# A change to a kernel

A Trainium2 kernel in raw Bass. Each change is traced through the code before it is run; then its result is given, and at the end why.

## The inputs

From the reference program:

~~~python
kernel_name = 'mk_adaln_d2_jaxref_r8_912b45'
~~~

The reference program's inputs, by name, type and shape:

~~~text
L0_attn_x: float32 [2, 2048, 128]
L0_attn_Wq: float32 [128, 128]
L0_attn_Wk: float32 [128, 128]
L0_attn_Wv: float32 [128, 128]
L0_ffn_w_gate: float32 [352, 128]
L0_ffn_w_up: float32 [352, 128]
L0_ffn_w_down: float32 [128, 352]
L0_c: float32 [2, 128]
L0_wmod: float32 [128, 768]
L1_attn_qk: float32 [128, 128]
L1_attn_ov: float32 [128, 128]
L1_ffn_gate_w: float32 [8, 128]
L1_ffn_lb_bias: float32 [8]
L1_ffn_expert_gate_w: float32 [8, 64, 128]
L1_ffn_expert_up_w: float32 [8, 64, 128]
L1_ffn_expert_down_w: float32 [8, 128, 64]
L1_ffn_shared_gate_w: float32 [128, 128]
L1_ffn_shared_up_w: float32 [128, 128]
L1_ffn_shared_down_w: float32 [128, 128]
L1_c: float32 [2, 128]
L1_wmod: float32 [128, 768]
~~~

## The kernel

This version passes the check below. Parts that the changes do not touch are left out, as marked.

~~~python
from contextlib import ExitStack
import concourse.bass as bass
import numpy as np
from concourse import mybir
P = 128
BATCH, SEQ, D = 2, 2048, 128
TILES = SEQ // P
GROUP = 4
GROUPS = TILES // GROUP
BANK = 512
INNER = 352
BLOCK = 16
EXPERTS, EI, SI = 8, 64, 128
PAIRS = EXPERTS // 2
UNITS = PAIRS + 1
# ... lines 16 to 19 left out
ROUND = 1.5 * 2.0 ** 22
TIES_DOWN = 1.0 - 2.0 ** -22
EXPONENT = 0x7F800000
ODD = V_W = P + 1
ALU = mybir.AluOpType
ACT = mybir.ActivationFunctionType
AX = mybir.AxisListType
F32, BF16, I32 = mybir.dt.float32, mybir.dt.bfloat16, mybir.dt.int32
F32R = mybir.dt.float32r
def score_chunks(layer, i):
    w = (i + 1) * P
    chunks = [(c, min(BANK, w - c)) for c in range(0, w, BANK)]
    if layer == 0 and i < TILES - 1:
# ... lines 33 to 42 stand in the diff
        for i in range(TILES):
            out[layer, i] = total
            total += lists(layer, i)
    return out, total
SCORES_BEFORE, SCORES = before(lambda l, i: len(score_chunks(l, i)))
TURNS_BEFORE, TURNS = before(lambda l, i: len(turn_chunks(l, i)))
SLOTS = 2 * TILES
FFN_LAG, DOWN_LAG = 6, 8
def group_at(slot, first):
    g, off = divmod(slot - first, GROUP)
    return g if off == 0 and 0 <= g < GROUPS else None
def early_group(slot, first):
    g, off = divmod(slot - first, 2)
    return g if off == 0 and 1 <= g < GROUPS else None
def input_turns(slot):
    firsts = (("fp4_in", FFN_LAG), ("norm2", DOWN_LAG + GROUP + 1), ("norm3", TILES + GROUP + 2))
    turns = [(kind, group_at(slot, first)) for kind, first in firsts if group_at(slot, first) is not None]
    if slot == NEXT_SLOT:
        turns.append(("next", 0))
    return turns if early_group(slot, K0_SLOT) is None else [("norm0", early_group(slot, K0_SLOT))] + turns
K0_SLOT, Q0_SLOT, V0_SLOT = -2, -1, 0
NEXT_SLOT = SLOTS - GROUP
# ... lines 65 to 73 left out
def turn_order():
    order = []
    for s in range(SLOTS):
        order += input_turns(s)
        for c in range(len(turn_chunks(*divmod(s, TILES)))):
            order.append(("probs", s, c))
            if c == 0 and ffn_tile(s, DOWN_LAG) is not None:
                order.append(("hq", s - DOWN_LAG))
    return order + [("norm3", GROUPS - 1)]
TURN_AT = {key: n + 1 for n, key in enumerate(turn_order())}
IN_TURN = len(TURN_AT)
XN_ORDER = []
for _s in range(SLOTS + 2):
    for _kind, _slot in (("norm2", NORM2_SLOT + 1), ("norm3", NORM3_SLOT + 2)):
        if group_at(_s, _slot) is not None:
            XN_ORDER.append((_kind, group_at(_s, _slot)))
XN_AT = {key: n for n, key in enumerate(XN_ORDER)}
Q_READY = 3 * GROUPS
# ... lines 92 to 98 stand in the diff
    with ctx:
        def sb(name, shape, dt=F32):
            return ctx.enter_context(nc.sbuf_tensor(name, shape, dt))
        def sem(name):
            return ctx.enter_context(nc.semaphore(name))
        x_sb = sb("x_sb", [P, BATCH * TILES, P])
        rope_cos = sb("rope_cos", [P, SEQ])
        rope_sin = sb("rope_sin", [P, SEQ])
# ... lines 107 to 113 stand in the diff
        fp4_s = sb("fp4_s", [P, 3, FP4_BLOCKS])
        ov_raw = sb("ov_raw", [P, P])
        wqT, wqrT, wkT, wkrT = (sb(n, [P, P]) for n in ("wqT", "wqrT", "wkT", "wkrT"))
        wv_g = sb("wv_g", [P, BATCH, P])
        qk_sb = sb("qk_sb", [P, P])
# ... lines 119 to 129 left out
        ident = sb("ident", [P, P])
        ident_b = sb("ident_b", [P, P], BF16)
        ones = sb("ones", [P, P])
        mask0 = sb("mask0", [P, P + 2], BF16)
        mask1 = sb("mask1", [P, P], BF16)
# ... lines 135 to 146 left out
        mod_now = sb("mod_now", [P, len(COLUMNS)])
        hT = sb("hT", [P, SEQ])
        hT_all = sb("hT_all", [P, BATCH * SEQ])
        fp4_raw, fp4_abs = hT_all[:, 0:FP4_W], hT_all[:, FP4_W:2 * FP4_W]
        q_parts, k_parts, h_parts = ([sb(f"{n}_high", [P, SEQ], F32R), sb(f"{n}_low", [P, SEQ], F32R)]
# ... lines 152 to 157 stand in the diff
        fp4_d = probs[:, 1, 0:BATCH * INNER].rearrange("p (b n) -> p b n", b=BATCH)
        silu_cb = probsT[:, 0, :].rearrange("p (n d) -> p n d", d=P)
        wmod_sb = hT_all[:, 2 * FP4_W:2 * FP4_W + 12 * P].rearrange("p (l n) -> p l n", l=2)
        up_t, low_t = hT[:, 2 * BANK:3 * BANK], hT[:, 3 * BANK:4 * BANK]
        row_max = sb("row_max", [P, 2, GROUP])
# ... lines 163 to 165 left out
        qa = sb("qa", [P, BANK])
        qp = sb("qp", [P, BANK])
        ha = sb("ha", [P, INNER])
        hp = sb("hp", [P, INNER])
        qs = sb("qs", [P, 3, BANK // BLOCK])
# ... lines 171 to 182 left out
        unselT = v_sb[:].rearrange("p t n -> p (t n)")[:, 0:SEQ].bitcast(BF16)
# ... lines 184 to 187 left out
        moe_s, moe_y = (probs[:, 0, n * 2 * BANK:(n + 1) * 2 * BANK].rearrange("p (k n) -> p k n", n=BANK)
                        for n in range(2))
        moe_h = probs[:, 1, :].rearrange("p (k n) -> p k n", n=BANK)
        moe_h_parts = [t[:].rearrange("p (k n) -> p k n", n=BANK) for t in k_parts]
        moe_in = q_parts[0][:].rearrange("p (k part n) -> p k part n", part=2, n=BANK)
        moe_w = [t[:, 0:3 * UNITS * P] for t in h_parts]
        DOWN_AT = 2 * UNITS * P
        ps = ctx.enter_context(nc.psum_tensor("ps", [P, 8 * BANK], F32))
        def bank(n, a=0, b=BANK, rows=P):
            return ps[0:rows, n * BANK + a:n * BANK + b]
        TURN, OUT_AT, GATE, UP = 4, 5, 6, 7
        DOWN = slice(2 * P, 3 * P)
# ... lines 200 to 211 left out
        zeroed = sem("zeroed")
# ... lines 213 to 222 left out
        v_proj_ready = sem("v_proj_ready")
        roped = sem("roped")
        q_ready = sem("q_ready")
        q_high = sem("q_high")
        keys_ready = sem("keys_ready")
# ... lines 228 to 233 stand in the diff
        exp_done = sem("exp_done")
        turned = sem("turned")
        copied = sem("copied")
        tanh_ready = sem("tanh_ready")
        var_ready = [sem(f"var_ready_{k}") for k in range(3)]
# ... lines 239 to 245 left out
        x_attn = sem("x_attn")
# ... lines 247 to 280 left out
        def fp4_rows(name):
            return [fp4_q[0:rows, fp4_at[name] + k * P:fp4_at[name] + (k + 1) * P] for k, rows in enumerate(K_SIZE)]
        blocks = lambda t: t.rearrange("p (k e) -> p k e", e=BLOCK)
        fp4_wide = lambda k: fp4_s[:, k, :].unsqueeze(2).to_broadcast([P, FP4_BLOCKS, BLOCK])
        SETUP_T = [[raw[:, RAW_AT["wq"], :], raw[:, RAW_AT["wk"], :], raw[0:EXPERTS, RAW_AT["gate_w"], :]],
                   [wv_s[:, b, :] for b in range(BATCH)],
                   fp4_rows("g"), fp4_rows("u")] + \
            [[fp4_d[:, b, k * P:k * P + rows] for k, rows in enumerate(K_SIZE)] for b in range(BATCH)]
        block = ctx.enter_context(nc.Block())
        @block.sync
        def _(sp):
            for l, c in enumerate((c0, c1)):
                sp.dma_start(raw[2 * l:2 * l + 2, RAW_AT["c"], :], c).then_inc(c_loaded, 16)
            for l, w in enumerate((wmod0, wmod1)):
                sp.dma_start(wmod_sb[:, l, :], w).then_inc(c_loaded, 16)
            for name, w in (("wq", wq), ("wk", wk), ("wv", wv)):
                sp.dma_start(raw[:, RAW_AT[name], :], w).then_inc(attn_w_loaded, 16)
            sp.dma_start(raw[0:EXPERTS, RAW_AT["gate_w"], :], gate_w).then_inc(attn_w_loaded, 16)
            def load_x(b, t, n, loaded):
                sp.dma_start(x_sb[:, b * TILES + t:b * TILES + t + n, :], x_view[:, b, t:t + n]).then_inc(loaded, 16)
            def load_rope(a, z, loaded):
                sp.dma_start(rope_cos[:, a:z], cos[:, a:z]).then_inc(loaded, 16)
                sp.dma_start(rope_sin[:, a:z], sin[:, a:z]).then_inc(loaded, 16)
            load_x(0, 0, TILES // 2, x_first_loaded)
            whole = INNER // P
            for name, w in (("g", w_gate), ("u", w_up)):
                at = fp4_at[name]
                sp.dma_start(fp4_raw[:, at:at + whole * P].rearrange("p (k h) -> p k h", h=P),
                             w[0:whole * P, :].rearrange("(k p) h -> p k h", p=P)).then_inc(fp4_w_loaded, 16)
                sp.dma_start(fp4_raw[0:INNER - whole * P, at + whole * P:at + (whole + 1) * P],
                             w[whole * P:, :]).then_inc(fp4_w_loaded, 16)
            sp.dma_start(fp4_raw[:, fp4_at["d"]:], w_down).then_inc(fp4_w_loaded, 16)
            load_rope(0, BANK, rope_first_loaded)
            load_x(0, TILES // 2, TILES // 2, x_loaded)
            sp.dma_start(qk_sb[:], qk).then_inc(layer1_w_loaded, 16)
            sp.dma_start(ov_raw[:], ov).then_inc(layer1_w_loaded, 16)
# ... lines 317 to 322 stand in the diff
                if n < 2:
                    sp.dma_start(moe_raw[:, at + 1:at + UNITS, :],
                                 pairs.rearrange("(q a) i h -> (a i) q h", a=2)).then_inc(moe_w_loaded, 16)
                else:
                    sp.dma_start(moe_raw[:, at + 1:at + UNITS, :].rearrange("h q (a i) -> h (q a) i", a=2),
                                 pairs.rearrange("e h i -> h e i")).then_inc(moe_w_loaded, 16)
            with sp.Fori(0, BATCH) as b:
                for g in range(GROUPS):
                    sp.wait_ge(out_ready, b * GROUPS + g + 1)
                    sp.dma_start(out_view[:, bass.ds(b * TILES + g * GROUP, GROUP), :],
                                 x_sb[:, bass.ds(b * TILES + g * GROUP, GROUP), :]).then_inc(out_stored, 16)
            sp.wait_ge(out_stored, 16 * BATCH * GROUPS)
        @block.gpsimd
        def _(pool):
            pool.memset(ident[:], 0.0).then_inc(zeroed, 1)
            for name in ("g", "u"):
                at = fp4_at[name] + (K_TILES - 1) * P
                pool.wait_ge(zeroed, 1 + (name == "u"))
                pool.memset(fp4_raw[K_SIZE[-1]:P, at:at + P], 0.0).then_inc(zeroed, 1)
            pool.wait_ge(zeroed, 3)
            pool.memset(mask0[:], 0.0).then_inc(zeroed, 1)
            pool.memset(mask1[:], 0.0).then_inc(zeroed, 1)
            pool.memset(half[:], -0.5).then_inc(zeroed, 1)
            pool.memset(ones[:], 1.0).then_inc(zeroed, 1)
            pool.memset(v_sb[:, :, P:V_W], 1.0).then_inc(zeroed, 1)
            pool.memset(unpick[:], 0.0).then_inc(zeroed, 1)
            pool.iota(priority[:], pattern=[[-1, EXPERTS]], base=EXPERTS, channel_multiplier=0,
                      allow_small_or_imprecise_dtypes=True).then_inc(zeroed, 1)
            pool.wait_ge(zeroed, 10)
            pool.affine_select(out=ident[:], in_=ident[:], compare_op=ALU.not_equal, fill=1.0, base=0,
                               pattern=[[-1, P]], channel_multiplier=1).then_inc(consts, 1)
            pool.affine_select(out=mask0[:], in_=mask0[:], compare_op=ALU.is_ge, fill=-BIG, base=1,
                               pattern=[[-1, P + 2]], channel_multiplier=1).then_inc(consts, 1)
            pool.affine_select(out=mask1[:], in_=mask1[:], compare_op=ALU.is_ge, fill=-BIG, base=0,
                               pattern=[[-1, P]], channel_multiplier=1).then_inc(consts, 1)
            uv = unpick[:].rearrange("p q (a i) -> p q a i", a=2)
            pool.affine_select(out=uv, in_=uv, compare_op=ALU.not_equal, fill=-BIG, base=0,
# ... lines 360 to 365 stand in the diff
            rsqrt_at(2, 1)
            rsqrt_at(2, 2)
            pool.wait_ge(fp4_scaled, 1)
            pool.tensor_tensor(fp4_q, fp4_q, fp4_abs, ALU.add).then_inc(fp4_rounded, 1)
            pool.wait_ge(fp4_rounded, 1)
            pool.tensor_tensor(fp4_q, fp4_q, fp4_abs, ALU.subtract).then_inc(fp4_rounded, 1)
            pool.wait_ge(fp4_rounded, 2)
            pool.tensor_tensor(blocks(fp4_q), blocks(fp4_q), fp4_wide(1), ALU.mult).then_inc(fp4_rounded, 1)
            with pool.Fori(0, BATCH) as b:
                def rsqrt(kind, n):
                    rsqrt_at(kind, b * NORM_GROUPS[kind] + n + 1)
                def modulate_1(g):
# ... lines 378 to 380 left out
                    pool.tensor_tensor(h, h, row(1), ALU.mult).then_inc(h_step, 1)
                    pool.wait_ge(h_step, b * 2 * GROUPS + 2 * g + 1)
                    pool.tensor_tensor(h, h, row(0), ALU.add).then_inc(h_step, 1)
                def hq_scaled(n):
# ... lines 385 to 387 left out
                    pool.tensor_tensor(hq[:, n % 2, :], ha[:], hp[:], ALU.add).then_inc(hq_step, 1)
# ... lines 389 to 392 left out
                    pool.tensor_tensor(blocks, blocks, qh[:, 2, :].unsqueeze(2).to_broadcast(
                        [P, INNER // BLOCK, BLOCK]), ALU.mult).then_inc(hq_ready, 1)
                def xq_scaled(g):
# ... lines 396 to 398 left out
                    pool.tensor_tensor(xq[:], qa[:], qp[:], ALU.add).then_inc(xq_step, 1)
# ... lines 400 to 403 left out
                    pool.tensor_tensor(blocks, blocks, qs[:, 2, :].unsqueeze(2).to_broadcast(
                        [P, GROUP * P // BLOCK, BLOCK]), ALU.mult).then_inc(xq_ready, 1)
                def rope_sum(g, which):
                    total = rope_t[:, 2 * which, :]
                    pool.wait_ge(roped, b * 4 * GROUPS + 4 * g + 2 * which + 2)
                    pool.tensor_tensor(total, total, rope_t[:, 2 * which + 1, :], ALU.add).then_inc(rope_summed, 1)
                def rope_low(g, which):
                    high, low = (t[:, g * BANK:(g + 1) * BANK] for t in (k_parts, q_parts)[which])
                    pool.wait_ge(rope_high, b * ROPE_SUMS + 2 * (g - 1) + which + 1)
                    pool.tensor_tensor(low, rope_t[:, 2 * which, :], high.bitcast(F32), ALU.subtract).then_inc(q_ready, 1)
                def keys_low(g):
                    cols = slice(g * BANK, (g + 1) * BANK)
                    pool.wait_ge(copied, b * IN_TURN + TURN_AT["norm2", g] + 1)
                    pool.tensor_tensor(h_parts[1][:, cols], hT[:, cols], h_parts[0][:, cols].bitcast(F32),
                                       ALU.subtract).then_inc(keys_ready, 1)
                for s in range(SLOTS):
                    at = lambda first: group_at(s, first)
# ... lines 421 to 449 left out
        def _(pe):
            pe.wait_ge(consts, 5)
            pe.wait_ge(c_loaded, 64)
            pe.transpose(bank(TURN, 0, 2 * BATCH), raw[0:2 * BATCH, RAW_AT["c"], :],
                         ident[0:2 * BATCH, 0:2 * BATCH]).then_inc(setup_pe, 1)
            pe.wait_ge(setup_act, 1)
            for n, (l, chunk) in enumerate(COLUMNS):
                mm = pe.matmul(bank(3, 2 * n, 2 * n + 2), wmod_sb[:, l, chunk * P:(chunk + 1) * P],
                               silu_c[:, 2 * l:2 * l + 2], start=True, stop=True)
            mm.then_inc(setup_pe, 1)
# ... lines 460 to 462 left out
            for b in range(BATCH):
                mm = pe.matmul(bank(2, b * P, (b + 1) * P), silu_cb[:, 2 + b, :], wmod_sb[:, 1, 2 * P:3 * P],
                               start=True, stop=True)
            mm.then_inc(setup_pe, 1)
            def turn_normed(g):
                for t in range(GROUP):
                    mm = pe.transpose(bank(TURN, t * P, (t + 1) * P), xn[:, g, t * P:(t + 1) * P], ident[:])
                mm.then_inc(turned, 1)
            def project_0(g, which):
                for dst, w in zip((GATE, UP), ((wkT, wkrT), (wqT, wqrT))[which]):
                    pe.matmul(bank(dst), w[:], hT[:, g * BANK:(g + 1) * BANK], start=True, stop=True).then_inc(proj_ready, 1)
            pe.wait_ge(attn_w_loaded, 16 * 4)
            for n, group in enumerate(SETUP_T):
                if n == 2:
# ... lines 477 to 479 left out
                    pe.wait_ge(copied, 1)
# ... lines 481 to 492 left out
                for k, src in enumerate(group):
                    mm = pe.transpose(bank(TURN + n % GROUP, k * P, k * P + src.shape[0], src.shape[1]), src,
                                      ident[0:src.shape[0], 0:src.shape[0]])
                mm.then_inc(setup_pe, 1)
            pe.wait_ge(setup_act, 1 + len(SETUP_T))
            def score_products(s, c):
                layer, i = divmod(s, TILES)
                keys = (k_parts, h_parts)[layer]
                start, width = score_chunks(layer, i)[c]
                last = c == len(score_chunks(layer, i)) - 1
                full = width // P * P
                tile = slice(i * P, (i + 1) * P)
                def products(cols, stop):
                    passes = ((0, 0), (0, 1), (1, 0))
                    for n, (q, k) in enumerate(passes):
# ... lines 508 to 521 stand in the diff
                    mm = pe.matmul(bank(UP, t * P, (t + 1) * P), hT[:, (g * GROUP + t) * P:(g * GROUP + t + 1) * P],
                                   weights[:, bass.ds(batch, 1), :].rearrange("p a n -> p (a n)"),
                                   start=True, stop=True)
                mm.then_inc(v_proj_ready, 1)
            def first_values_and_scores(b, batch):
                pe.wait_ge(roped, (b + 1) * 4 * GROUPS + 4)
# ... lines 528 to 532 left out
            with pe.Fori(0, BATCH) as b:
                def bank_free(key):
                    pe.wait_ge(copied, b * IN_TURN + TURN_AT[key])
                def out_of_bank(key):
                    pe.wait_ge(copied, b * IN_TURN + TURN_AT[key] + 1)
                def turn_group(key):
                    kind, g = key
                    if kind == "fp4_in":
                        pe.wait_ge(xq_ready, b * GROUPS + g + 1)
                        bank_free(key)
                        for t in range(GROUP):
                            mm = pe.transpose(bank(TURN, t * P, (t + 1) * P), xq[:, t * P:(t + 1) * P], ident[:])
                        mm.then_inc(turned, 1)
# ... lines 546 to 554 left out
                def project_0_in(s):
                    k, q, v = (early_group(s, first) for first in (K0_SLOT, Q0_SLOT, V0_SLOT))
# ... lines 557 to 561 left out
                    if k is not None:
                        out_of_bank(("norm0", k))
                        pe.wait_ge(v_ready, b * 2 * GROUPS + k)
# ... lines 565 to 577 left out
                def scores(s, c):
                    layer, i = divmod(s, TILES)
                    done = min(c, len(score_chunks(*divmod(s - 1, TILES))) - 1)
                    pe.wait_ge(exp_done, b * SCORES + SCORES_BEFORE[divmod(s - 1, TILES)] + done + 1)
                    if i % GROUP == 0 and c == 0:
                        pe.wait_ge(q_ready, b * Q_READY + (2 * GROUPS + i // GROUP + 1 if layer else 2 * (i // GROUP) + 2))
                        if layer:
                            pe.wait_ge(keys_ready, b * GROUPS + i // GROUP + 1)
                    if layer == 0 and i % GROUP == GROUP - 1 and i + 1 < TILES and c == 0:
                        pe.wait_ge(q_ready, b * Q_READY + 2 * (i // GROUP) + 3)
                    score_products(s, c)
# ... lines 589 to 601 stand in the diff
                        pe.wait_ge(x_attn, b * SLOTS + s)
                    if s > DOWN_LAG:
                        pe.wait_ge(x_ffn, b * TILES + min(s - DOWN_LAG, TILES))
                def values(s, c):
                    layer, i = divmod(s, TILES)
                    out_of_bank(("probs", s, c))
# ... lines 608 to 619 stand in the diff
                    g, t = divmod(n, GROUP)
                    if t == 0:
                        out_of_bank(("fp4_in", g))
                    if n >= 1:
                        pe.wait_ge(gu_used, b * TILES + n)
                    if v1_group(n + FFN_LAG) is not None:
                        pe.wait_ge(v_ready, b * 2 * GROUPS + GROUPS + v1_group(n + FFN_LAG) + 1)
# ... lines 627 to 631 left out
                    if early_group(s, V0_SLOT) is not None:
                        pe.wait_ge(v_ready, b * 2 * GROUPS + early_group(s, V0_SLOT) + 1)
# ... lines 634 to 639 left out
                def turn_hq(n):
                    pe.wait_ge(hq_ready, b * TILES + n + 1)
                    bank_free(("hq", n))
                    for k, size in enumerate(K_SIZE):
                        mm = pe.transpose(bank(TURN, k * P, (k + 1) * P, size),
                                          hq[:, n % 2, k * P:k * P + size], ident[:])
                    mm.then_inc(turned, 1)
                def down(n):
                    out_of_bank(("hq", n))
                    outputs_read(n + DOWN_LAG)
                    for k, size in enumerate(K_SIZE):
                        mm = pe.matmul(bank(OUT_AT, DOWN.start, DOWN.stop), hqT[0:size, k * P:(k + 1) * P],
                                       w_dg[0:size, bass.ds(b, 1), k, :].rearrange("p a n -> p (a n)"),
                                       start=(k == 0), stop=(k == K_TILES - 1))
                    mm.then_inc(down_ready, 1)
                def project_1(s):
# ... lines 656 to 659 left out
                    if g is not None:
                        pe.matmul(bank(GATE), qk_sb[:], hT[:, g * BANK:(g + 1) * BANK],
# ... lines 662 to 666 left out
                def logits(g):
# ... lines 668 to 672 left out
                    if g < 3:
                        pe.wait_ge(v_ready, b * 2 * GROUPS + GROUPS + min(g + 3, GROUPS))
                    for t in range(GROUP):
                        mm = pe.matmul(bank(UP, t * EXPERTS, (t + 1) * EXPERTS), hT_group[:, t * P:(t + 1) * P],
                                       router_T[:], start=True, stop=True)
                    mm.then_inc(logits_ready, 1)
                for s in range(SLOTS):
# ... lines 680 to 706 left out
                pe.wait_ge(v_ready, (b + 1) * 2 * GROUPS + 1)
# ... lines 708 to 710 left out
            pe.wait_ge(copied, BATCH * IN_TURN + 1)
            for n in range(3 * UNITS):
                mm = pe.transpose(bank(4 + n // GROUP, n % GROUP * P, (n % GROUP + 1) * P), moe_raw[:, n, :], ident[:])
            mm.then_inc(moe_w_turned, 1)
            pe.wait_ge(unsel_ready, 1)
            for t in range(BATCH * TILES):
                half_bank = bank(t // 8, (t % 8) * EI, (t % 8 + 1) * EI).bitcast(BF16)
                mm = pe.transpose(half_bank, unsel[:, t, :], ident_b[:])
                if t % TILES == TILES - 1:
                    mm.then_inc(unsel_turned, 1)
# ... lines 721 to 723 left out
            with pe.Fori(0, BATCH) as b:
                def moe_gate_up(n):
                    g, u = divmod(n, UNITS)
                    pair = 2 * (n % 2)
                    if n >= 2:
                        pe.wait_ge(moe_product, b * UNITS * GROUPS + n - 1)
# ... lines 730 to 744 left out
                def moe_out(n):
                    g, u = divmod(n, UNITS)
                    pe.wait_ge(moe_h_ready, b * UNITS * GROUPS + n + 1)
# ... lines 748 to 750 left out
                    three_passes(bank(6), DOWN_AT + u * P, high, low, u == 0, u == UNITS - 1).then_inc(moe_down, 1)
                def turn_y(g):
# ... lines 753 to 755 left out
                    for t in range(GROUP):
                        mm = pe.transpose(bank(TURN + g % 2, t * P, (t + 1) * P), moe_y[:, g % 2, t * P:(t + 1) * P],
                                          ident[:])
                    mm.then_inc(moe_turned, 1)
# ... lines 760 to 772 left out
        def _(act):
            act.wait_ge(setup_pe, 1)
            act.activation(silu_c[:], bank(TURN, 0, 2 * BATCH), ACT.Silu).then_inc(setup_act, 1)
            def turned_group(n):
                act.wait_ge(setup_pe, n + 4)
                return bank(TURN + n % GROUP)
            src = turned_group(0)
            for n, (plain, rot) in enumerate(((wqT, wqrT), (wkT, wkrT))):
                cols = src[:, n * P:(n + 1) * P]
                act.activation(plain[:], cols, ACT.Copy)
                from_pairs, to_pairs = (t.rearrange("p (i two) -> p i two", two=2) for t in (cols, rot[:]))
                act.activation(to_pairs[:, :, 0], from_pairs[:, :, 1], ACT.Copy, scale=-1.0)
                act.activation(to_pairs[:, :, 1], from_pairs[:, :, 0], ACT.Copy)
            act.activation(router_T[:], src[:, 2 * P:2 * P + EXPERTS], ACT.Copy).then_inc(setup_act, 1)
            act.activation(wv_g[:].rearrange("p b n -> p (b n)"), turned_group(1)[:, 0:BATCH * P],
                           ACT.Copy).then_inc(setup_act, 1)
            act.wait_ge(turned, 1)
            act.activation(hT[:, 0:BANK], bank(TURN), ACT.Identity, scale=mod_col[:, 0, 1:2],
                           bias=mod_col[:, 0, 0:1]).then_inc(copied, 1)
            act.wait_ge(fp4_rounded, 3)
            for b in range(BATCH):
                act.activation(fp4_d[:, b, :], fp4_q[:, fp4_at["d"]:], ACT.Copy,
                               scale=mod_col[:, b, GB0:GB0 + 1]).then_inc(fp4_gated, 1)
            for n in range(2):
                act.activation(w_guT[:, n * INNER:(n + 1) * INNER], turned_group(2 + n)[:, 0:INNER],
                               ACT.Copy).then_inc(setup_act, 1)
            for b in range(BATCH):
                src = turned_group(4 + b).rearrange("p (k n) -> p k n", n=P)
                act.activation(w_dg[:, b, 0:K_TILES - 1, :], src[:, 0:K_TILES - 1, :], ACT.Copy)
                act.activation(w_dg[0:K_SIZE[-1], b, K_TILES - 1, :], src[0:K_SIZE[-1], K_TILES - 1, :],
                               ACT.Copy).then_inc(setup_act, 1)
            def put_v_at(g, n):
                act.wait_ge(v_proj_ready, n + 1)
                act.activation(v_sb[:, g * GROUP:(g + 1) * GROUP, 0:P],
                               bank(UP).rearrange("p (t d) -> p t d", d=P), ACT.Copy).then_inc(v_ready, 1)
            def first_exp(b):
                start, width = score_chunks(0, 0)[0]
                act.wait_ge(max_ready, (b + 1) * SLOTS + 1)
                act.activation(probs[:, 0, start:start + width], ps[:, start:start + width], ACT.Exp,
# ... lines 812 to 814 left out
            with act.Fori(0, BATCH) as b:
                def filled(key):
                    act.wait_ge(turned, b * IN_TURN + TURN_AT[key] + 1)
                def copy_group(key):
                    kind, g = key
                    filled(key)
                    if kind == "fp4_in":
                        act.activation(xqT[:], bank(TURN), ACT.Copy).then_inc(copied, 1)
# ... lines 823 to 826 left out
                    cols = slice(g * BANK, (g + 1) * BANK)
                    if kind == "norm2":
                        act.activation(h_parts[0][:, cols], bank(TURN), ACT.Identity, **args)
                    if kind != "norm3":
                        act.activation(hT[:, cols], bank(TURN), ACT.Identity, **args).then_inc(copied, 1)
                        return
                    if g:
# ... lines 834 to 839 stand in the diff
                    if early_group(s, V0_SLOT) is not None:
                        put_v(early_group(s, V0_SLOT), early_group(s, V0_SLOT))
                    if g is not None:
                        act.wait_ge(proj_ready, b * 5 * GROUPS + 4 * GROUPS + g + 1)
                        act.activation(q_parts[0][:, g * BANK:(g + 1) * BANK], bank(GATE), ACT.Copy,
                                       scale=float(D) ** -0.5).then_inc(q_high, 1)
                    if v is not None:
                        put_v(v, GROUPS + v)
                def exp(s, c):
                    start, width = score_chunks(*divmod(s, TILES))[c]
                    if c == 0:
                        act.wait_ge(max_ready, b * SLOTS + s + 1)
                        if s >= 2:
                            last = len(turn_chunks(*divmod(s - 2, TILES))) - 1
                            act.wait_ge(turned, b * IN_TURN + TURN_AT["probs", s - 2, last] + 1)
                    width = min(width, SEQ - start)
                    act.activation(probs[:, s % 2, start:start + width], ps[:, start:start + width], ACT.Exp,
# ... lines 857 to 862 left out
                def copy_hq(n):
                    filled(("hq", n))
                    act.activation(hqT[:, 0:2 * P], bank(TURN, 0, 2 * P), ACT.Copy)
                    act.activation(hqT[0:K_SIZE[2], 2 * P:3 * P], bank(TURN, 2 * P, 3 * P, K_SIZE[2]),
                                   ACT.Copy).then_inc(copied, 1)
                def copy_probs(s, c):
                    layer, i = divmod(s, TILES)
                    n = TURNS_BEFORE[layer, i] + c
                    filled(("probs", s, c))
# ... lines 872 to 885 stand in the diff
                                   ACT.Copy).then_inc(rope_high, 1)
                act.activation(mod_now[:], mod_col[:, bass.ds(b, 1), :].rearrange("p a n -> p (a n)"), ACT.Copy)
                act.activation(mod_next[:], mod_col[:, bass.ds(BATCH - 1 - b, 1), :].rearrange("p a n -> p (a n)"),
                               ACT.Copy).then_inc(setup_act, 1)
                act.wait_ge(setup_act, b + 1 + 1 + len(SETUP_T))
                for s in range(SLOTS):
# ... lines 892 to 916 left out
                act.wait_ge(copied, b * IN_TURN + IN_TURN + 1)
# ... lines 918 to 920 left out
            act.activation(moe_w[0][:, 0:DOWN_AT + P], ps[:, 4 * BANK:4 * BANK + DOWN_AT + P],
                           ACT.Copy).then_inc(moe_w_ready, 1)
            for n in range(BATCH):
                act.wait_ge(unsel_turned, n + 1)
                act.activation(unselT[:, n * SEQ:(n + 1) * SEQ], ps[:, n * SEQ // 2:(n + 1) * SEQ // 2].bitcast(BF16),
                               ACT.Copy).then_inc(unselT_ready, 1)
            with act.Fori(0, BATCH) as b:
                N = UNITS * GROUPS
                def put_y(g):
                    act.wait_ge(moe_down, b * N + (g + 1) * UNITS)
                    if g >= 2:
                        act.wait_ge(moe_turned, b * GROUPS + g - 1)
                    act.activation(moe_y[:, g % 2, :], bank(6), ACT.Copy, scale=gb_now[:, 0:1]).then_inc(moe_y_ready, 1)
# ... lines 934 to 939 left out
                act.activation(gb_now[:], mod_col[:, bass.ds(b, 1), GB1:GB1 + 1].rearrange("p a n -> p (a n)"),
                               ACT.Copy).then_inc(gb_ready, 1)
                act.wait_ge(gb_ready, b + 1)
                for n in range(N):
# ... lines 944 to 948 left out
                    act.activation(moe_h_parts[0][:, n % MOE_DEPTH, :], moe_h[:, n % MOE_DEPTH, :],
                                   ACT.Copy).then_inc(moe_h_high, 1)
# ... lines 951 to 954 left out
        def _(dve):
            steps = [0]
            def link(ins):
                steps[0] += 1
                ins.then_inc(dve_step, 1)
                dve.wait_ge(dve_step, steps[0])
            dve.wait_ge(setup_act, 1)
            dve.wait_ge(zeroed, 10)
            for n in range(2 * BATCH):
                last = dve.tensor_scalar(silu_cb[:, n, :], ones[:], silu_c[:, n:n + 1], None, ALU.mult)
            last.then_inc(setup_dve, 1)
# ... lines 966 to 975 left out
            def send_statistics(kind, link):
                carry_wait()
                for k in range(GROUP):
                    ins = dve.bn_aggr(mv[:, kind, k, :], bn[:, kind, k, :])
                link(ins)
                dve.tensor_scalar(veps[:, kind, :], mv[:, kind, :, 1], LN_EPS, None, ALU.add).then_inc(var_ready[kind], 1)
            def first_tile(batch, t):
                return x_sb[:, bass.ds(batch * TILES + t, 1), :].rearrange("p t d -> p (t d)")
            def first_statistics(batch, g, link):
                for t in range(GROUP):
                    ins = dve.bn_stats(bn[:, 2, t, :], first_tile(batch, g * GROUP + t))
                link(ins)
                send_statistics(2, link)
            def first_normalise(b, batch, g):
                dve.wait_ge(rstd_ready[2], (b + 1) * GROUPS + g + 1)
                for t in range(GROUP):
                    ins = dve.tensor_scalar(xn[:, g, t * P:(t + 1) * P], first_tile(batch, g * GROUP + t), mv[:, 2, t, 0:1],
                                            rstd[:, 2, t:t + 1], ALU.subtract, ALU.mult)
                ins.then_inc(xn0_ready, 1)
            def first_rotate(b, which, link):
                high, low = (t[:, 0:BANK] for t in (k_parts, q_parts)[which])
                total = rope_t[:, 2 * which, :]
                for n in range(2):
                    dve.wait_ge(proj_ready, (b + 1) * 5 * GROUPS + 2 * which + n + 1)
                    dve.tensor_tensor(rope_t[:, 2 * which + n, :], bank((GATE, UP)[n]),
                                      (rope_cos, rope_sin)[n][:, 0:BANK], ALU.mult).then_inc(roped, 1)
# ... lines 1002 to 1014 left out
            for b in range(BATCH):
                last = dve.tensor_scalar(wv_s[:, b, :], raw[:, RAW_AT["wv"], :], mod_col[:, b, GA0:GA0 + 1], None,
                                         ALU.mult)
            last.then_inc(setup_dve, 1)
# ... lines 1019 to 1028 left out
            dve.tensor_scalar(fp4_abs, fp4_abs, 1.0, ROUND, ALU.max, ALU.mult).then_inc(fp4_scaled, 1)
# ... lines 1030 to 1044 left out
            def first_maximum(b):
                start, width = score_chunks(0, 0)[0]
# ... lines 1047 to 1051 left out
            with dve.Fori(0, BATCH) as b:
                count = [0]
                def link(ins):
                    count[0] += 1
                    ins.then_inc(dve_step, 1)
                    dve.wait_ge(dve_step, b * STEPS_PER_BATCH + setup_steps + count[0])
                def x_tile(t, n=1):
                    return x_sb[:, bass.ds(b * TILES + t, n), :].rearrange("p t d -> p (t d)")
                def statistics(kind, tiles):
                    for t in tiles:
                        ins = dve.bn_stats(bn[:, kind, t % GROUP, :], x_tile(t))
                    if t % GROUP == GROUP - 1:
                        link(ins)
                        send_statistics(kind, link)
                def normalise(kind, n, g):
                    dve.wait_ge(rstd_ready[kind], b * NORM_GROUPS[kind] + n + 1)
                    for t in range(GROUP):
                        ins = dve.tensor_scalar(xn[:, g, t * P:(t + 1) * P], x_tile(g * GROUP + t), mv[:, kind, t, 0:1],
                                                rstd[:, kind, t:t + 1], ALU.subtract, ALU.mult)
                    return ins
                def normalise_in_slot(s):
                    at = lambda first: group_at(s, first + 1)
# ... lines 1074 to 1081 left out
                def rotate(g, which, banks):
                    cols = slice(g * BANK, (g + 1) * BANK)
                    if g >= 1:
                        dve.wait_ge(q_ready, b * Q_READY + 2 * g - 1 + which)
                    for n in range(2):
                        dve.wait_ge(proj_ready, b * 5 * GROUPS + 4 * g + 2 * which + n + 1)
                        dve.tensor_tensor(rope_t[:, 2 * which + n, :], bank(banks[n]),
                                          (rope_cos, rope_sin)[n][:, cols], ALU.mult).then_inc(roped, 1)
                def norm_0_statistics(g):
                    statistics(2, range(g * GROUP, (g + 1) * GROUP))
                def maximum(s, c):
                    chunks = score_chunks(*divmod(s, TILES))
                    start, width = chunks[c]
                    dve.wait_ge(scores_ready, b * SCORES + SCORES_BEFORE[divmod(s, TILES)] + c + 1)
                    single = len(chunks) == 1
# ... lines 1097 to 1099 left out
                    ins = dve.tensor_reduce(dst, ps[:, start:start + width], AX.X, ALU.max, negate=single)
                    if single:
                        ins.then_inc(max_ready, 1)
                    else:
                        ins.then_inc(max_part, 1)
                        if c == len(chunks) - 1:
                            dve.wait_ge(max_part, b * MAX_PARTS + parts_before[divmod(s, TILES)] + len(chunks))
                            dve.tensor_reduce(neg_max[:, s % 2:s % 2 + 1], row_max[:, s % 2, 0:len(chunks)], AX.X,
                                              ALU.max, negate=True).then_inc(max_ready, 1)
                def finish(s):
# ... lines 1110 to 1115 stand in the diff
                    if ffn_tile(s, DOWN_LAG) is not None:
                        add_down(s - DOWN_LAG)
                    dve.wait_ge(x_attn, b * SLOTS + s + 1)
                    carry_wait()
                    statistics(0, [i])
                    if ffn_tile(s, DOWN_LAG) is not None:
                        statistics(1, [s - DOWN_LAG])
                def quantise(a, m, src, n_blocks, scales, last_wait):
# ... lines 1124 to 1127 left out
                    link(dve.tensor_scalar(scales[:, 2, :], scales[:, 0, :], 1.0 / 6.0, 1e-12, ALU.mult, ALU.max))
                    link(dve.reciprocal(scales[:, 1, :], scales[:, 2, :]))
                    link(dve.scalar_tensor_tensor(
                        out=by_block(a), in0=by_block(src), scalar=TIES_DOWN,
                        in1=scales[:, 1, :].unsqueeze(2).to_broadcast([P, n_blocks, BLOCK]), op0=ALU.mult, op1=ALU.mult))
                    link(dve.tensor_scalar(m.bitcast(I32), a.bitcast(I32), EXPONENT, None,
                                           ALU.bitwise_and))
                    last = dve.tensor_scalar(m, m, 1.0, ROUND, ALU.max, ALU.mult)
                    return last
# ... lines 1137 to 1142 left out
                def combine(n):
                    dve.wait_ge(tanh_ready, b * TILES + n + 1)
                    link(dve.scalar_tensor_tensor(out=silu_g[:, n % 2, :], in0=silu_g[:, n % 2, :], scalar=1.0,
                                                  in1=bank(GATE, 0, INNER), op0=ALU.add, op1=ALU.mult))
                    dve.scalar_tensor_tensor(out=silu_g[:, n % 2, :], in0=silu_g[:, n % 2, :], scalar=0.5,
                                             in1=bank(UP, 0, INNER), op0=ALU.mult, op1=ALU.mult).then_inc(gu_used, 1)
# ... lines 1149 to 1154 left out
                def add_down(n):
                    dve.wait_ge(down_ready, b * TILES + n + 1)
                    dve.tensor_tensor(x_tile(n), x_tile(n), bank(OUT_AT, DOWN.start, DOWN.stop),
                                      ALU.add).then_inc(x_ffn, 1)
                    dve.wait_ge(x_ffn, b * TILES + n + 1)
                def take_logits(g):
                    dve.wait_ge(copied, b * IN_TURN + TURN_AT["norm3", g] + 1)
                    dve.tensor_copy(hT_all[:, bass.ds(b * SEQ + g * BANK, BANK)], hT_group[:])
                    dve.wait_ge(logits_ready, b * GROUPS + g + 1)
                    dve.tensor_tensor(logits_sb[:, bass.ds(b * TILES + g * GROUP, GROUP), :], bank(UP, 0, GROUP * EXPERTS).rearrange(
                        "p (t e) -> p t e", e=EXPERTS), lb_row[:].unsqueeze(1).to_broadcast([P, GROUP, EXPERTS]),
                                      ALU.add).then_inc(logits_sum, 1)
                def q_low(g):
                    cols = slice(g * BANK, (g + 1) * BANK)
                    dve.wait_ge(q_high, b * GROUPS + g + 1)
                    dve.scalar_tensor_tensor(out=q_parts[1][:, cols], in0=bank(GATE), scalar=float(D) ** -0.5,
                                             in1=q_parts[0][:, cols].bitcast(F32), op0=ALU.mult,
                                             op1=ALU.subtract).then_inc(q_ready, 1)
                link(dve.tensor_copy(mod_row_now[:], mod_row[:, bass.ds(b, 1), :, :].rearrange("p a k n -> p (a k) n")))
                for s in range(SLOTS):
                    following = len(score_chunks(*divmod(s + 1, TILES))) if s + 1 < SLOTS else 0
# ... lines 1176 to 1209 left out
            def link(ins):
                steps[0] += 1
                ins.then_inc(dve_step, 1)
                dve.wait_ge(dve_step, steps[0])
# ... lines 1214 to 1217 left out
            scores, key, first, second, rest, weight = rt
# ... lines 1219 to 1225 left out
            def split_input(b, g):
# ... lines 1227 to 1229 left out
                if g >= 2:
                    dve.wait_ge(moe_gu_ready, b * UNITS * GROUPS + (g - 1) * UNITS)
# ... lines 1232 to 1240 left out
            dve.tensor_scalar(unsel[:, :, 0:EXPERTS], key, -1.0, 1.0, ALU.mult, ALU.add).then_inc(unsel_ready, 1)
# ... lines 1242 to 1253 left out
            dve.tensor_reduce(totals[:, EXPERTS:2 * EXPERTS], key.rearrange("p t e -> p e t"), AX.X,
                              ALU.add).then_inc(totals_ready, 1)
# ... lines 1256 to 1275 left out
            with dve.Fori(0, BATCH) as b:
# ... lines 1277 to 1282 left out
                def add_y(g):
                    dve.wait_ge(moe_turned, b * GROUPS + g + 1)
                    tiles = x_sb[:, bass.ds(b * TILES + g * GROUP, GROUP), :].rearrange("p t d -> p (t d)")
                    dve.tensor_tensor(tiles, tiles, bank(TURN + g % 2), ALU.add).then_inc(out_ready, 1)
                for n in range(N):
# ... lines 1288 to 1290 left out
                    dve.tensor_tensor(moe_h[:, n % MOE_DEPTH, :], moe_s[:, n % 2, :], bank(2 * (n % 2) + 1),
                                      ALU.mult).then_inc(moe_product, 1)
# ... lines 1293 to 1312 left out
def kernel(**inputs):
# ... lines 1314 to 1317 left out
    for name in _INS:
        a = np.ascontiguousarray(inputs[name])
        arrays[f"in_{name}"] = a
        args.append(nc.dram_tensor(f"in_{name}", a.shape, mybir.dt.from_np(a.dtype), kind="ExternalInput").ap())
    tables = []
    for name, a in zip(("cos", "sin"), rope_tables()):
        arrays[f"table_{name}"] = a
        tables.append(nc.dram_tensor(f"table_{name}", a.shape, F32, kind="ExternalInput").ap())
# ... lines 1326 to 1329 left out
~~~

## The check

Each version is built for the chip and then run in the instruction-level simulator with its race detector on. The run must end, and the outputs must be finite and agree with the reference within bounds. A version can fail by a data race, a semaphore race, a deadlock, NaN or inf, wrong values, a read of memory that it has not written, or a refusal by the build. The simulator fills memory that was never written with NaN and refuses most reads of bytes that still belong to an earlier tile.

## Change 1, to the kernel above

~~~diff
--- before.py
+++ after.py
@@ -33,10 +33,10 @@
         chunks[-1] = (chunks[-1][0], chunks[-1][1] + 1)
     return chunks
 def turn_chunks(layer, i):
-    tiles = [(j, P) for j in range(i + 1)]
-    if layer == 0 and i < TILES - 1:
-        tiles.append((i + 1, 1))
+    tiles = list(range(i + 1))
     return [tiles[c:c + GROUP] for c in range(0, len(tiles), GROUP)]
+def looks_ahead(layer, i):
+    return layer == 0 and i < TILES - 1
 def before(lists):
     total, out = 0, {}
     for layer in range(2):
@@ -92,7 +92,7 @@
 ROPE_SUMS = 2 * (GROUPS - 1)
 NORM_GROUPS = (2 * GROUPS, GROUPS, GROUPS)
 parts_before, MAX_PARTS = before(lambda l, i: len(score_chunks(l, i)) if len(score_chunks(l, i)) > 1 else 0)
-STEPS_PER_BATCH = 185
+STEPS_PER_BATCH = 200
 def build(nc, x, cos, sin, wq, wk, wv, w_gate, w_up, w_down, c0, wmod0, qk, ov, gate_w, lb_bias,
           e_gate, e_up, e_down, s_gate, s_up, s_down, c1, wmod1, out):
     ctx = ExitStack()
@@ -107,7 +107,8 @@
         RAW = ["c", "wq", "wk", "wv", "gate_w"]
         raw = sb("raw", [P, len(RAW), P])
         RAW_AT = {name: n for n, name in enumerate(RAW)}
-        moe_raw = sb("moe_raw", [P, 3 * UNITS, P])
+        late = sb("late", [P, TILES * V_W])
+        moe_raw = late[:, 0:3 * UNITS * P].rearrange("p (n d) -> p n d", d=P)
         wv_s = sb("wv_s", [P, BATCH, P])
         FP4_W = 2 * K_TILES * P + INNER
         FP4_BLOCKS = FP4_W // BLOCK
@@ -152,6 +153,8 @@
                                      for n in ("q", "k", "h"))
         rope_t = sb("rope_t", [P, 4, BANK])
         v_sb = sb("v_sb", [P, TILES, V_W])
+        EDGE = slice(P - 32, P)
+        v_edge = late[:].rearrange("p (t n) -> p t n", n=V_W)
         probs = sb("probs", [P, 2, SEQ])
         probsT = sb("probsT", [P, 4, BANK])
         fp4_q = probs[:, 0, 0:FP4_W]
@@ -228,6 +231,7 @@
         rope_summed = sem("rope_summed")
         rope_high = sem("rope_high")
         v_ready = sem("v_ready")
+        v_edge_loaded = sem("v_edge_loaded")
         scores_ready = sem("scores_ready")
         max_part = sem("max_part")
         max_ready = sem("max_ready")
@@ -317,6 +321,20 @@
             sp.dma_start(lb_row[:], lb_bias.partition_broadcast(P)).then_inc(layer1_w_loaded, 16)
             load_rope(BANK, SEQ, rope_loaded)
             load_x(1, 0, TILES, x_loaded)
+            def edge_rows(g):
+                tiles = slice(g * GROUP, (g + 1) * GROUP)
+                sp.dma_start(v_edge[P - 1:P, tiles, :], v_sb[0:1, tiles, :]).then_inc(v_edge_loaded, 16)
+            sp.wait_ge(zeroed, 11)
+            for b in range(BATCH):
+                for g in range(GROUPS):
+                    sp.wait_ge(v_ready, b * 2 * GROUPS + g + 1)
+                    if b and g == 0:
+                        sp.wait_ge(x_attn, b * SLOTS)
+                    if b or g:
+                        sp.wait_ge(v_edge_loaded, 16 * (b * GROUPS + g))
+                    edge_rows(g)
+            sp.wait_ge(v_edge_loaded, BATCH * 16 * GROUPS)
+            sp.wait_ge(x_attn, (BATCH - 1) * SLOTS + TILES)
             for n, (shared, pairs) in enumerate(((s_gate, e_gate), (s_up, e_up), (s_down, e_down))):
                 at = n * UNITS
                 sp.dma_start(moe_raw[:, at, :], shared).then_inc(moe_w_loaded, 16)
@@ -360,6 +378,7 @@
                                pattern=[[-2, PAIRS], [-1, 2], [0, EI]], channel_multiplier=1).then_inc(consts, 1)
             pool.wait_ge(consts, 4)
             pool.tensor_copy(ident_b[:], ident[:]).then_inc(consts, 1)
+            pool.memset(late[:], 0.0).then_inc(zeroed, 1)
             def rsqrt_at(kind, n):
                 pool.wait_ge(var_ready[kind], n)
                 pool.tensor_tensor(rstd[:, kind, :], veps[:, kind, :], half[:], ALU.pow).then_inc(rstd_ready[kind], 1)
@@ -508,14 +527,16 @@
                         mm = pe.matmul(ps[:, cols], q_parts[q][:, tile], keys[k][:, cols],
                                        start=(n == 0), stop=(stop and n == len(passes) - 1))
                     return mm
-                mm = products(slice(start, start + full), not last)
+                beyond = 2 if width > full else 0
+                within = beyond if full < BANK else 0
+                mm = products(slice(start, start + full + within), not last)
                 if last:
-                    mm = pe.matmul(ps[:, start + full - P:start + full], ident_b[:],
-                                   (mask0, mask1)[layer][:, 0:P], start=False, stop=True)
-                    if width > full:
-                        beyond = slice(start + full, start + full + 2)
-                        products(beyond, False)
-                        mm = pe.matmul(ps[:, beyond], ident_b[:], mask0[:, P:P + 2], start=False, stop=True)
+                    mm = pe.matmul(ps[:, start + full - P:start + full + within], ident_b[:],
+                                   (mask0, mask1)[layer][:, 0:P + within], start=False, stop=True)
+                    if beyond > within:
+                        next_bank = slice(start + full, start + full + beyond)
+                        products(next_bank, False)
+                        mm = pe.matmul(ps[:, next_bank], ident_b[:], mask0[:, P:P + beyond], start=False, stop=True)
                 mm.then_inc(scores_ready, 1)
             def project_v_of(batch, g, weights):
                 for t in range(GROUP):
@@ -589,13 +610,12 @@
                 def turn_probs(s, c):
                     layer, i = divmod(s, TILES)
                     first, chunk = c * BANK, turn_chunks(layer, i)[c]
-                    last = first + sum(size for _, size in chunk)
+                    last = first + len(chunk) * P
                     need = max(k for k, (at, w) in enumerate(score_chunks(layer, i)) if at < last)
                     pe.wait_ge(exp_done, b * SCORES + SCORES_BEFORE[layer, i] + need + 1)
                     bank_free(("probs", s, c))
-                    for k, (j, size) in enumerate(chunk):
-                        mm = pe.transpose(bank(TURN, k * P, (k + 1) * P, size),
-                                          probs[:, s % 2, j * P:j * P + size], ident[:])
+                    for k, j in enumerate(chunk):
+                        mm = pe.transpose(bank(TURN, k * P, (k + 1) * P), probs[:, s % 2, j * P:(j + 1) * P], ident[:])
                     mm.then_inc(turned, 1)
                 def outputs_read(s):
                     if s >= 1:
@@ -608,12 +628,11 @@
                     chunks = turn_chunks(layer, i)
                     if c == 0:
                         outputs_read(s)
-                        pe.wait_ge(v_ready, b * 2 * GROUPS + (GROUPS + i // GROUP if layer else
-                                                              min((i + 1) // GROUP, GROUPS - 1)) + 1)
-                    for k, (j, size) in enumerate(chunks[c]):
+                        pe.wait_ge(v_ready, b * 2 * GROUPS + (GROUPS if layer else 0) + i // GROUP + 1)
+                    for k, j in enumerate(chunks[c]):
                         n = TURNS_BEFORE[layer, i] + c
-                        mm = pe.matmul(bank(OUT_AT, 0, V_W), probsT[0:size, n % 4, k * P:(k + 1) * P],
-                                       v_sb[0:size, j, :], start=(c == 0 and k == 0),
+                        mm = pe.matmul(bank(OUT_AT, 0, V_W), probsT[:, n % 4, k * P:(k + 1) * P],
+                                       v_sb[:, j, :], start=(c == 0 and k == 0),
                                        stop=(c == len(chunks) - 1 and k == len(chunks[c]) - 1))
                     mm.then_inc(pv_done, 1)
                 def gate_up(n):
@@ -834,6 +853,8 @@
                         act.wait_ge(logits_sum, b * GROUPS + g)
                     act.activation(hT_group[:], bank(TURN), ACT.Identity, **args).then_inc(copied, 1)
                 def put_v(g, n):
+                    if n >= GROUPS:
+                        act.wait_ge(v_edge_loaded, b * 16 * GROUPS + 16 * (g + 1))
                     put_v_at(g, b * 2 * GROUPS + n)
                 def put_projected(s):
                     g, v = group_at(s, Q1_SLOT), v1_group(s)
@@ -872,14 +893,8 @@
                     if n >= 4:
                         act.wait_ge(pv_done, b * TURNS + n - 3)
                     chunk = turn_chunks(layer, i)[c]
-                    full = sum(P for _, size in chunk if size == P)
-                    ins = None
-                    if full:
-                        ins = act.activation(probsT[:, n % 4, 0:full], bank(TURN, 0, full), ACT.Copy)
-                    if chunk[-1][1] == 1:
-                        ins = act.activation(probsT[0:1, n % 4, full:full + P], bank(TURN, full, full + P, 1),
-                                             ACT.Copy)
-                    ins.then_inc(copied, 1)
+                    full = len(chunk) * P
+                    act.activation(probsT[:, n % 4, 0:full], bank(TURN, 0, full), ACT.Copy).then_inc(copied, 1)
                 def round_rope(g, which):
                     act.wait_ge(rope_summed, b * ROPE_SUMS + 2 * (g - 1) + which + 1)
                     act.activation((k_parts, q_parts)[which][0][:, g * BANK:(g + 1) * BANK], rope_t[:, 2 * which, :],
@@ -1110,6 +1125,13 @@
                     layer, i = divmod(s, TILES)
                     dve.wait_ge(pv_done, b * TURNS + TURNS_BEFORE[layer, i] + len(turn_chunks(layer, i)))
                     acc = bank(OUT_AT, 0, V_W)
+                    if looks_ahead(layer, i):
+                        if (i + 1) % GROUP == 0 or i == 0:
+                            dve.wait_ge(v_edge_loaded, b * 16 * GROUPS + 16 * ((i + 1) // GROUP + 1))
+                        edge = acc[EDGE, :]
+                        link(dve.scalar_tensor_tensor(out=edge, in0=v_edge[EDGE, i + 1, :],
+                                                      scalar=probs[EDGE, s % 2, (i + 1) * P:(i + 1) * P + 1],
+                                                      in1=edge, op0=ALU.mult, op1=ALU.add))
                     link(dve.reciprocal(rsum[:, s % 2:s % 2 + 1], acc[:, P:V_W]))
                     dve.scalar_tensor_tensor(out=x_tile(i), in0=acc[:, 0:P], scalar=rsum[:, s % 2:s % 2 + 1],
                                              in1=x_tile(i), op0=ALU.mult, op1=ALU.add).then_inc(x_attn, 1)
~~~

### Trace

1. The hunks, in order.
 - `turn_chunks` drops the one-column look-ahead tile, and `looks_ahead` is new.
 - `STEPS_PER_BATCH` goes from 185 to 200.
 - `moe_raw` becomes a view of the new `late`, [P, 16*129].
 - `v_edge` is a view of all of `late`, `EDGE` is partitions 96..127, and `v_edge_loaded` is a new semaphore.
 - SP gains eight row copies from `v_sb` partition 0 to `v_edge` partition 127, with waits, ahead of the MoE weight loads.
 - Pool gains a memset of `late`, which adds one to `zeroed`.
 - `score_products` folds the two look-ahead columns into the main matmul when they fit in the bank.
 - `turn_probs`, `values` and `copy_probs` lose their size-1 cases.
 - `put_v` waits on `v_edge_loaded` for layer 1.
 - `finish` adds a DVE multiply-add on 32 rows of PSUM bank 5.

2. Turn counts. Slot 0 has tiles [0], one chunk. Slot 3 has [0..3], one chunk (two before). Slot 15 has four chunks. A batch holds 40 + 40 = 80 probability turns. `TURN_AT`, `IN_TURN` and `TURNS` are all derived from `turn_chunks`, so the waits on `copied`, `turned` and `pv_done` move together. Slot 3 now has one turn beside two score chunks of slot 4. Slot 19 beside slot 20 had that same shape in layer 1, and its code takes the same functions. The main PE loop body is left out, so its interleaving is not seen.

3. Link count. The new `link(...)` in `finish` runs for layer 0, i = 0..14, which is 15 links. 185 + 15 = 200 matches.

4. Sizes and the memset. `late` is 2064 floats and `moe_raw` takes 15*128 = 1920, so it fits. Growth is 144 floats, 576 bytes per partition; the total cannot be formed. `zeroed` stands at 10 (three, then seven) when Pool passes `pool.wait_ge(zeroed, 10)`, and the new memset makes 11. It cannot meet a wait for 10 early, because it is issued after that wait. SP's `wait_ge(zeroed, 11)` covers the memset and the ones column of `v_sb`.

5. Does the SP queue stall something that used to be early? All x, rope and layer-1 loads precede the new waits. What follows is the MoE loads and the output stores, and both belong to the phase after the attention loop. The printed transposes of `moe_raw` come after the loop. PE's wait on `moe_w_loaded` is in a part left out.

6. Row copies, by hand.
 - b=0, g=0: wait `v_ready` 1, copy tiles 0..3, semaphore to 16.
 - g=1: wait `v_ready` 2 and edge 16, copy tiles 4..7, to 32.
 - g=3: to 64.
 - b=1, g=0: wait `v_ready` 9, `x_attn` 32, edge 64, then copy, to 80.
 - Last: edge 112, to 128.
 
 Only one copy is in flight at a time, so no partial count can be filled by a second DMA; this is the sharing hazard the Trainium skill describes under "Why a DMA increments its semaphore by 16". Each copy is [1,4,129] to [1,4,129] with no partition step in a later dimension.

7. Can a copy lose its source? `v_sb` group g is next overwritten by the layer-1 `put_v`, which waits `b * 16 * GROUPS + 16 * (g + 1)`: 16..64 in batch 0, 80..128 in batch 1. Batch 1's layer-0 values are written after those waits on the same ScalarE queue, so they are behind the copies too.

8. Can `finish` read `v_edge` early or late? i=0 waits 16 and reads tile 1. i=3 waits 32 and reads tile 4. i=11 waits 64 and reads tile 12. i=14 reads tile 15, already covered. Batch 1, i=0 waits 80. Batch 1's first overwrite waits `x_attn` 32, behind every batch 0 reader. Neighbouring copies touch other tiles' bytes. The MoE load waits `x_attn` 48, past slot 14 of batch 1, the last reader. Does any of this close a cycle? Copy g needs only `v_ready` of group g, produced in slots 0, 2, 4 and 6 by `early_group`, before slots 3, 7 and 11 ask for it. Batch 1, g=0 needs batch 0 finished, which no event behind that copy gates.

9. The arithmetic. `mask0` keeps columns j <= p+1, so column 128 survives for p=127 only. Rows 96..126 have probability exp(-BIG) = 0 against a zero from the memset. Row 127 gets prob times V row 0 of tile i+1, and column 128 of `v_edge` is 1.0, so the row sum gains the probability as well. This equals the dropped size-1 matmul. The `link` waits before the reciprocal reads `acc`, which the same-engine read-after-write needs.

10. Legality of the operation. `in0` and the pointer scalar are SBUF starting at partition 96, and `in1` is the only PSUM input. Output is fp32 in PSUM at quadrant 3. There is one SBUF tensor input, so the hang clause for two SBUF tensors in different quadrants does not apply. The next `start=True` in `values` overwrites whatever bits remain.

11. Bank 5 ownership. DVE touches it after `pv_done` of all turns of s. PE's next writes there, `down` and `values`, go through `outputs_read`, which waits `x_attn` of s. That increment comes from the last operation of the attention part of `finish`, after the new one.

12. The new read of `probs[EDGE, s % 2, (i+1)*P]`. Written before? PE waits `exp_done` of the last score chunk, whose width includes the column, and then `pv_done` follows. Overwritten too soon? `exp(s+2)` waits only for `turned` of slot s, which does not cover this DVE read. It also waits `max_ready` for s+2. `following` is the chunk count of s+1 inside slot s, with `first_maximum` ahead of the loop, so `maximum(s+2)` belongs to slot s+1. `finish(s)` takes `s - DOWN_LAG`, matching slot s of the turn order, so its linked multiply-add completes before that maximum is issued. The call order itself is left out.

13. Scores. i=0: full = 128, width 129, beyond = within = 2, products over columns 0..129, mask over 0..129 from `mask0[:, 0:130]`. i=2: 386 columns, inside the bank. i=3: full = 512, within = 0, and the two columns go to bank 1 with their own start. The even count is kept for float32r. Mask column 129 is masked everywhere. The extra keys lie in the same group of 512, or in the next one, for which `scores` waits `q_ready` at i % 4 == 3.

14. `values`: the wait is now `i // GROUP`, and `v_sb[:, j, :]` has j <= i. Bank UP reuse does not lean on the removed look-ahead wait: `project_0_in` waits `v_ready` for k explicitly, and a separate wait exists for the V0 group. `copy_probs` writes 128*len columns, exactly what the values matmuls read.

15. Weighing. No printed line gives a fault. The riskiest access is the DVE read of `probs` against `exp(s+2)`, closed by `act.wait_ge(max_ready, b * SLOTS + s + 1)` with the DVE slot order. The left-out loop bodies and the space total keep some doubt. The version is expected to pass.

Verdict before the run: it passes the check (chance of passing: 85 in 100).

### Result

The version passed the check. It also gave the right result on a Trainium2 chip.

## Why change 1 passed

A near version failed with a semaphore race:

~~~text
SemaphoreRace: SP (I-81) increments semaphore 130:v_edge_loaded from 32 to 48 and is not ordered after DVE (I-5232)'s wait for it >= 32, which can be met by SP (I-79) (incremented it to 32) and also by this update: on hardware the wait may pass after either.
~~~

From that version to this one:

~~~diff
--- before.py
+++ after.py
@@ -331,4 +331,6 @@
                     if b and g == 0:
                         sp.wait_ge(x_attn, b * SLOTS)
+                    if b or g:
+                        sp.wait_ge(v_edge_loaded, 16 * (b * GROUPS + g))
                     edge_rows(g)
             sp.wait_ge(v_edge_loaded, BATCH * 16 * GROUPS)
~~~

The easiest place to break is the shared semaphore `v_edge_loaded`: eight SP copies add 16 each, and DVE and ScalarE wait for intermediate totals. The line that holds it is `sp.wait_ge(v_edge_loaded, 16 * (b * GROUPS + g))`, run under `if b or g:` before each later `edge_rows(g)`.

The near version lacks those two lines. Its third copy then needs only `v_ready` at 3, while DVE at batch 0, i=3 waits for 16 * (4 // 4 + 1) = 32 before reading tile 4. The message names this case: I-81 takes the count from 32 to 48, I-79 took it to 32, and DVE's wait for 32 can be met by either.

The message gives one half of the ordering rule: an increment ordered after the wait is safe. One ordered after the increments that the wait counted is safe too, and the added line gives that order. The Trainium skill, "Why a DMA increments its semaphore by 16 and not by 1", says why it matters: engines finish independently, and two DMAs in flight on one semaphore can fill each other's count. For HWDGE it adds that 16 − k arrives at once. Here k is under 16, so part of the count would come immediately. DVE could then read an unlanded row 127. That harm on a chip was not run. With the line, copy n+1 starts only after all n totals have arrived.

The trace in hindsight. The forecast was right. Step 6 decided it: "Only one copy is in flight at a time", with waits running from 16 up to 112.

Step 8 is false where it says "produced in slots 0, 2, 4 and 6 by `early_group`". `early_group` requires `1 <= g < GROUPS`, so with `V0_SLOT` 0 it gives groups 1, 2 and 3 in slots 2, 4 and 6; group 0 never comes from it. The no-cycle conclusion stands.

Step 12 rested on left-out call order for `maximum` and `finish`, and steps 2 and 5 left PE lines unseen. The clean run settles the doubts about a `probs` race, the space total and a deadlock.

Step 15 ranked the `probs` read riskiest; the near version broke at the semaphore closed in step 6.

To carry over. When a change adds several DMAs that raise one semaphore while other engines wait for intermediate totals, check that each DMA is issued only after the previous total has been waited for in full, or after the other engines' waits for the earlier totals.
